# A change to a kernel

A Trainium2 kernel in raw Bass. Each change is traced through the code before it is run; then its result is given, and at the end why.

## The inputs

The reference program's inputs, by name, type and shape:

~~~text
x: float32 [32, 128, 128]
ctx_1024: float32 [32, 128, 128]
L0_attn_Wq: float32 [128, 1024]
L0_attn_Wk: float32 [128, 1024]
L0_attn_Wv: float32 [128, 1024]
L0_attn_Wo: float32 [1024, 128]
L0_attn_betas: float32 [1, 16, 1, 64]
L0_xattn_Wq: float32 [128, 128]
L0_xattn_Wk: float32 [128, 128]
L0_xattn_Wv: float32 [128, 128]
L0_ffn_Wg: float32 [128, 8]
L0_ffn_bg: float32 [8]
L0_ffn_W1: float32 [8, 128, 512]
L0_ffn_b1: float32 [8, 512]
L0_ffn_W2: float32 [8, 512, 128]
L0_ffn_b2: float32 [8, 128]
~~~

## The kernel

This version passes the check below. Parts that the changes do not touch are left out, as marked.

~~~python
from contextlib import ExitStack
import numpy as np
import concourse.bass as bass
from concourse import mybir
F32 = mybir.dt.float32
F32R = mybir.dt.float32r
U32 = mybir.dt.uint32
ALU = mybir.AluOpType
ACT = mybir.ActivationFunctionType
X = mybir.AxisListType.X
P = 128
B = 32
D = 128
H = 16
SEG = 2
L = 64
DK = 64
C = 16
J = L // H
HF = C * DK
BANK = 512
EPS = 1e-5
SM_SCALE = 1.0 / np.sqrt(DK)
E = 8
HID = 512
FT = HID // P
G = 4
NG = B // G
NT = B + E - 1
def shape_constants():
# ... lines 31 to 33 left out
    z_sum = np.concatenate([(head[:, None] == np.arange(odd, L // J, 2)[None, :]) & (seg[:, None] <= 1 - n)
                            for odd in range(2) for n in range(2)], axis=1).astype(np.float32)
# ... lines 36 to 48 left out
    def row(values):
        return np.tile(np.asarray(values, np.float32).reshape(1, -1), (P, 1))
# ... lines 51 to 60 left out
CONST_AT = {}
# ... lines 62 to 67 left out
NCONST = _at
def run_steps(eng, step, n, peeled=1):
    for i in range(peeled):
        step(i, 0, True, i > 0)
        step(i, 1, True, True)
    with eng.Fori(peeled, n // 2) as i:
        step(i, 0, True, True)
        step(i, 1, True, True)
    if n % 2:
        step(n // 2, 0, True, True)
    step(n // 2, n % 2, False, True)
def is_step(t, *values):
    return isinstance(t, int) and t in values
def norm_act(act, n, ready, sq_ready):
    act.wait_ge(ready, 3)
    act.activation(n["dev"][:, :], n["var"][:, :], ACT.Sqrt).then_inc(sq_ready, 1)
def norm_dve(dve, stats, n, ready, sq_ready):
    mean, var, rstd, tmp = (n[k][:, :] for k in ("mean", "var", "rstd", "tmp"))
    def col(c):
        return stats[:, :, c:c + 1].rearrange("p b o -> p (b o)")
# ... lines 88 to 92 left out
    dve.tensor_scalar(var, var, 1.0 / D, EPS, ALU.mult, ALU.add)
    dve.scalar_tensor_tensor(rstd, tmp, 0.25, tmp, ALU.mult, ALU.mult).then_inc(ready, 1)
    dve.wait_ge(ready, 2)
    dve.tensor_tensor(var, var, rstd, ALU.add).then_inc(ready, 1)
    dve.wait_ge(sq_ready, 1)
    dve.reciprocal(rstd, n["dev"][:, :]).then_inc(ready, 1)
    dve.wait_ge(ready, 4)
    dve.tensor_tensor(tmp, rstd, rstd, ALU.mult).then_inc(ready, 1)
    dve.wait_ge(ready, 5)
    dve.tensor_tensor(tmp, tmp, var, ALU.mult).then_inc(ready, 1)
    dve.wait_ge(ready, 6)
    dve.tensor_scalar(tmp, tmp, -0.5, 1.5, ALU.mult, ALU.add).then_inc(ready, 1)
    dve.wait_ge(ready, 7)
    dve.tensor_tensor(rstd, rstd, tmp, ALU.mult).then_inc(ready, 1)
    dve.wait_ge(ready, 8)
def attention_phase(nc, consts, const, r_all, stats, x, Wq, Wk, Wv, Wo, betas, scratch_qv, scratch_z):
    with ExitStack() as ctx:
        def sb(name, shape):
            return ctx.enter_context(nc.sbuf_tensor(name, shape, F32))
        def sem(name):
            return ctx.enter_context(nc.semaphore(name))
        def cst(name):
            return const[:, CONST_AT[name][0]:CONST_AT[name][1]]
        w_k, w_q, w_v = (ctx.enter_context(nc.sbuf_tensor(n, [P, 2, HF], F32R)) for n in ("w_k", "w_q", "w_v"))
        w_o = sb("w_o", [P, C // 2, D])
        xT = ctx.enter_context(nc.sbuf_tensor("xT", [P, B + 1, 2, P], F32R))
        x_cur = [ctx.enter_context(nc.sbuf_tensor(f"x_cur{i}", [P, 2, P], F32R)) for i in range(2)]
        gate = sb("gate", [SEG * H, DK])
        ungate = sb("ungate", [P, H, DK])
        qk_tok = sb("qk_tok", [P, C, 2 * DK])
        e_qk = sb("e_qk", [P, C, 2 * DK])
        qv_out = sb("qv_out", [P, C, 2 * DK])
        k_sum = sb("k_sum", [P, DK])
        z = sb("z", [SEG * H, DK])
        zg = sb("zg", [SEG * H, DK])
# ... lines 128 to 142 left out
        banks = [ctx.enter_context(nc.psum_tensor(f"bank{i}", [P, BANK], F32)) for i in range(6)]
        proj_bank, turn_bank, score_bank = banks[0:2], banks[2:4], banks[4:6]
        mix = ctx.enter_context(nc.psum_tensor("mix", [P, 2, BANK], F32))
        first_bank = [b[:, :] for b in banks] + [mix[:, 0, :], mix[:, 1, :]]
        qk_bank = score_bank + turn_bank
        XL = 4
        x_loaded = [sem(f"x_loaded{i}") for i in range(XL)]
        ident_loaded, const_loaded = sem("ident_loaded"), sem("const_loaded")
        wk_loaded, wq_loaded, wv_loaded, wo_loaded = (sem(n) for n in ("wk_loaded", "wq_loaded", "wv_loaded", "wo_loaded"))
# ... lines 152 to 156 left out
        k_evac, q_evac, v_evac = sem("k_evac"), sem("q_evac"), sem("v_evac")
        q_cut, k_cut, q_grown, k_grown = sem("q_cut"), sem("k_cut"), sem("q_grown"), sem("k_grown")
        sk_ready, sq_ready, k_summed = sem("sk_ready"), sem("sq_ready"), sem("k_summed")
        zc_ready, z_rec, z_ready = sem("zc_ready"), sem("z_rec"), sem("z_ready")
        stored_qv, stored_z, z_loaded = sem("stored_qv"), sem("stored_z"), sem("z_loaded")
# ... lines 162 to 171 left out
        out_ready, res_ready = sem("out_ready"), sem("res_ready")
        block = ctx.enter_context(nc.Block())
        @block.sync
        def _(sp):
# ... lines 176 to 181 left out
            for dst, w, ready in zip(raw, (Wk, Wq, Wv), (wk_loaded, wq_loaded, wv_loaded)):
                sp.dma_start(dst, w.rearrange("d (a b) -> d a b", b=P)).then_inc(ready, 16)
            sp.dma_start(const[:, rest], consts[:, rest]).then_inc(const_loaded, 16)
            sp.dma_start(w_o[:, :, :], Wo.rearrange("(c p) m -> p c m", p=P)).then_inc(wo_loaded, 16)
            def step(half, p, one, two):
                if not one:
                    return
                t = 2 * half + p
                sp.wait_ge(v_evac, t + 1)
                sp.wait_ge(sq_ready, 2 * t + 2)
                sp.dma_start(scratch_qv[bass.ds(t, 1)].rearrange("o p c e -> (o p) c e"), qv_out[:, :, :]).then_inc(stored_qv, 16)
                sp.wait_ge(stored_qv, 16 * (t + 1))
                for n in range(SEG):
                    src = scratch_qv[bass.ds(t, 1), n * L:(n + 1) * L]
                    sp.dma_start(pos_qv[p][n * L:(n + 1) * L, :, :],
                                 src.rearrange("o (h j) c e -> (o j c) h e", j=J)).then_inc(qv_loaded[p], 16)
                sp.wait_ge(z_ready, t + 1)
                sp.dma_start(scratch_z[bass.ds(t, 1)].rearrange("o two n i v -> (o two n i) v"), zg[:, :]).then_inc(stored_z, 16)
                if two:
                    sp.wait_ge(mem_evac, 4 * t)
                sp.wait_ge(stored_z, 16 * (t + 1))
                for odd in range(2):
                    sp.dma_start(zg_all[odd * L:(odd + 1) * L, :, :, :],
                                 scratch_z[bass.ds(t, 1), odd].to_broadcast([L, SEG, H // 2, DK])).then_inc(z_loaded, 16)
            run_steps(sp, step, B)
        @block.gpsimd
        def _(pool):
            by_parity = betas.rearrange("o (i two) q v -> two (o i) (q v)", two=2)
            for r in range(2 * SEG):
                pool.dma_start(gate[r * H // 2:(r + 1) * H // 2, :], by_parity[r // SEG]).then_inc(beta_loaded, 16)
            pool.dma_start(ungate[:, :, :], betas.rearrange("o h q v -> (o q) h v").to_broadcast([P, H, DK])).then_inc(beta_loaded, 16)
            def stage_x(t, p):
                if not is_step(t, 0, 1):
                    pool.wait_ge(v_proj, 2 * (t - 1))
                pool.tensor_copy(x_cur[p][:, :, :], xT[:, bass.ds(t, 1), :, :].rearrange("p o a c -> p (o a) c")).then_inc(x_staged, 1)
            pool.memset(xT[:, B:B + 1, :, :].bitcast(F32), 0.0).then_inc(x_pad, 1)
            pool.wait_ge(x_pad, 1)
            pool.wait_ge(xt_low, B // 4)
            stage_x(0, 0)
            def step(half, p, one, two):
                t = 2 * half + p
                if one:
                    stage_x(t + 1, 1 - p)
                if two:
                    q = 1 - p
                    u = t - 1
                    pool.wait_ge(sq_inv, t)
                    if not is_step(u, 0):
                        pool.wait_ge(ps_turned, 4 * u)
                    pool.tensor_tensor(ps[:, :, DK:], pos_qv[q][:, :, 0:DK],
                                       sq_rec[:, :].unsqueeze(2).to_broadcast([P, H, DK]), ALU.mult).then_inc(sqn_ready, 1)
                    if is_step(u, 0):
                        pool.wait_ge(gate_ready, 2)
                    if not is_step(u, 0):
                        pool.wait_ge(att_ready, 4 * u)
                    for n in range(SEG):
                        s = slice(n * L, (n + 1) * L)
                        pool.tensor_tensor(lhs[0:L, 1 - n, :, :], pos_qv[q][s, :, DK:], ungate[s, :, :], ALU.mult).then_inc(vg_ready, 1)
                        pool.wait_ge(vg_ready, 2 * u + n + 1)
                if one:
                    pool.wait_ge(sk_ready, 2 * t + 2)
                    if not is_step(t, 0):
                        pool.wait_ge(zc_ready, t)
                    for i, c in enumerate((8, 4, 2, 1)):
                        dst = e_qk[:, 0:c, DK:] if c > 1 else k_sum[:, :].unsqueeze(1)
                        pool.tensor_tensor(dst, e_qk[:, 0:c, DK:], e_qk[:, c:2 * c, DK:], ALU.add).then_inc(k_summed, 1)
                        pool.wait_ge(k_summed, 4 * t + i + 1)
                    for hh in range(2):
                        pool.wait_ge(row_inv, 2 * t + hh + 1)
                        if hh == 0 and not is_step(t, 0):
                            pool.wait_ge(ps_turned, 4 * t)
                        s = slice(8 * hh, 8 * hh + 8)
                        pool.tensor_tensor(ps[:, s, 0:DK], s_exp[:, s, :],
                                           row_rec[:, s].unsqueeze(2).to_broadcast([P, 8, L]), ALU.mult).then_inc(p_ready, 1)
            run_steps(pool, step, B)
        @block.tensor
        def _(pe):
            pe.wait_ge(ident_loaded, 16)
            for g in range(B // 4):
                if 4 * g % (B // XL) == 0:
                    pe.wait_ge(x_loaded[4 * g // (B // XL)], 16)
                for i in range(4):
                    last = pe.transpose(first_bank[g][:, i * P:(i + 1) * P], r_all[:, 4 * g + i, :], cst("ident"))
                last.then_inc(xt_ready, 1)
            def attend(w, n):
                if n == 0:
                    pe.wait_ge(vg_ready, 2 * w + 2)
                    pe.wait_ge(psT_evac, 4 * w + 4)
                    pe.wait_ge(mem_evac, 4 * w + 4)
                for h in range(H):
                    odd, at = h % 2, h // 2 * L
                    last = pe.matmul(mix[odd * DK:(odd + 1) * DK, n, at:at + L], lhs[:, 1 - n, h, :],
                                     psT[:, h, n * L:(n + 1) * L], start=True, stop=True)
                last.then_inc(att_ready, 2)
            def output(w):
                pe.wait_ge(att_evac, w + 1)
                for c in range(C // 2):
                    last = pe.matmul(proj_bank[1][:, 0:D], attT[:, c, :], w_o[:, c, :], start=(c == 0), stop=(c == C // 2 - 1))
                last.then_inc(out_ready, 1)
            def step(half, p, one, two):
# ... lines 282 to 286 left out
                def project(bank, w, hh, done):
                    for i, (a, b) in enumerate(((0, 0), (0, 1), (1, 0))):
                        last = pe.matmul(bank[hh][:, :], x_cur[p][:, a, :], w[:, b, hh * BANK:(hh + 1) * BANK],
                                         start=(i == 0), stop=(i == 2))
                    last.then_inc(done, 1)
                def turn_qk(f):
                    if f < 2 and not is_step(t, 0):
                        pe.wait_ge(shifted, 2 * t - 1 + f)
                    if f == 0:
                        pe.wait_ge(q_evac, 2 * t + 2)
                    if f >= 2:
                        pe.wait_ge(sq_ready, 2 * t + f - 1)
                    for i in range(4):
                        last = pe.transpose(qk_bank[f][:, i * P:(i + 1) * P], qk_tok[:, 4 * f + i, :], cst("ident"))
                    last.then_inc(turned, 1)
                def turn_ps(f):
                    if f >= 2:
                        pe.wait_ge(psT_evac, 4 * u + f - 1)
                    elif one:
                        pe.wait_ge(qT_evac, 4 * t + f + 3)
                        pe.wait_ge(kT_evac, 4 * t + f + 3)
                    else:
                        pe.wait_ge(psT_evac, 4 * u + f - 1)
                    if f == 0:
                        pe.wait_ge(sqn_ready, t)
                    if f % 2 == 0:
                        pe.wait_ge(p_ready, 2 * u + f // 2 + 1)
                    for i in range(4):
                        last = pe.transpose(turn_bank[f % 2][:, i * P:(i + 1) * P], ps[:, 4 * f + i, :], cst("ident"))
                    last.then_inc(ps_turned, 1)
                def remember(n):
                    if n == 0:
                        pe.wait_ge(qv_loaded[q], 32 * (hq + 1))
                        if not is_step(u, 0):
                            pe.wait_ge(att_evac, u)
                    k = (P, L)[n]
                    for h in range(H):
                        odd, at = h % 2, (h // 2 % 4 * 2 + n) * DK
                        last = pe.matmul(mix[odd * DK:(odd + 1) * DK, h // 8, at:at + DK], pos_qv[q][0:k, h, 0:DK],
                                         pos_qv[q][0:k, h, DK:], start=True, stop=True)
                    last.then_inc(mem_ready, 1)
                def score(hh):
                    if hh == 0:
                        pe.wait_ge(qT_evac, 4 * t + 4)
                        pe.wait_ge(kT_evac, 4 * t + 4)
                    for i in range(8):
                        if i == 0:
                            tok = J * 8 * hh
                            pe.matmul(score_bank[hh][:, 0:L], qT[:, tok:tok + 2 * J, :], kT[:, tok:tok + J, :],
                                      start=True, stop=True)
                        for n in range(1 if i == 0 else 0, SEG):
                            tok = n * L + J * (8 * hh + i)
                            last = pe.matmul(score_bank[hh][n * L:(n + 1) * L, i * L:(i + 1) * L],
                                             qT[:, tok:tok + J, :], kT[:, tok:tok + J, :], start=True, stop=True)
                    last.then_inc(scored, 1)
                if one:
                    pe.wait_ge(x_staged, t + 1)
                    if not is_step(t, 0):
                        pe.wait_ge(z_rec, t)
                    if is_step(t, 0):
                        pe.wait_ge(w_split, 2)
                    project(proj_bank, w_k, 0, k_proj)
                    if not is_step(t, 0):
                        pe.wait_ge(v_evac, t)
                    project(proj_bank, w_k, 1, k_proj)
                if three:
                    attend(t - 2, 0)
                for hh in range(2):
                    if is_step(t, 0):
                        pe.wait_ge(w_split, 4)
                    if one:
                        if is_step(t, 1):
                            pe.wait_ge(qT_evac, hh + 3)
                            pe.wait_ge(kT_evac, hh + 3)
                        elif not is_step(t, 0):
                            pe.wait_ge(psT_evac, 4 * t - 5 + hh)
                        project(turn_bank, w_q, hh, q_proj)
                for hh in range(2):
                    if is_step(t, 0):
                        pe.wait_ge(w_split, 6)
                    if one:
                        pe.wait_ge(k_evac, 2 * t + hh + 1)
                        pe.wait_ge(sk_ready, 2 * t + hh + 1)
                        project(proj_bank, w_v, hh, v_proj)
                    if three and hh == 0:
                        attend(t - 2, 1)
                if one:
                    for f in range(4):
                        turn_qk(f)
                if three:
                    if one:
                        pe.wait_ge(v_evac, t + 1)
                    else:
                        pe.wait_ge(res_ready, t - 2)
                    output(t - 2)
                if is_step(t, 0):
                    pe.wait_ge(const_loaded, 16)
                    pe.wait_ge(wo_loaded, 16)
                if two:
                    turn_ps(0)
                    turn_ps(1)
                    remember(0)
                    remember(1)
                if one:
                    score(0)
                    score(1)
                if one:
                    pe.wait_ge(k_summed, 4 * t + 4)
                    pe.wait_ge(v_evac, t + 1)
                    pe.matmul(proj_bank[0][0:SEG * H, 0:DK], cst("z_sum"), k_sum[:, :], start=True, stop=True).then_inc(zc_ready, 1)
                if two:
                    turn_ps(2)
                    turn_ps(3)
            run_steps(pe, step, B)
            for n in range(SEG):
                attend(B - 1, n)
            pe.wait_ge(res_ready, B - 1)
            output(B - 1)
        @block.scalar
        def _(act):
            for g in range(B // 4):
                act.wait_ge(xt_ready, g + 1)
                act.activation(xT[:, 4 * g:4 * g + 4, 0, :], first_bank[g].rearrange("p (b c) -> p b c", b=4), ACT.Copy).then_inc(xt_evac, 1)
            def exp_scores(b, hh):
                act.wait_ge(shifted, 2 * b + hh + 1)
                s = slice(8 * hh, 8 * hh + 8)
                act.activation(s_exp[:, s, :], s_exp[:, s, :], ACT.Exp, scale=float(SM_SCALE)).then_inc(exped, 1)
            def evac_att(w, i):
                if i == 0:
                    act.wait_ge(att_ready, 4 * w + 4)
                odd, odd_c = i // 2, i % 2
                src = mix[odd * DK:(odd + 1) * DK, :, :].rearrange("p n (t c two) -> p two c (n t)", c=C // 2, two=2)[:, odd_c]
                dst = attT[odd_c * DK:(odd_c + 1) * DK, :, :].rearrange("p c (g two j) -> p two c g j", two=2, j=J)[:, odd]
                last = act.activation(dst, src.rearrange("p c (g j) -> p c g j", j=J), ACT.Copy)
                if i == 3:
                    last.then_inc(att_evac, 1)
            def step(half, p, one, two):
# ... lines 424 to 426 left out
                def evac_qk(slot, hh):
# ... lines 428 to 432 left out
                    if hh == 0 and slot == 1 and not is_step(t, 0):
                        act.wait_ge(turned, 4 * t)
                        act.wait_ge(sq_ready, 2 * t)
                        act.wait_ge(k_summed, 4 * t)
                    act.activation(e_qk[:, c, s], bank, ACT.Relu, scale=-1.0).then_inc(cut, 1)
                    act.activation(qk_tok[:, c, s], bank, ACT.Copy).then_inc(evac, 1)
                    act.wait_ge(cut, 2 * t + hh + 1)
                    act.activation(e_qk[:, c, s], e_qk[:, c, s], ACT.Exp, scale=-1.0).then_inc(grown, 1)
                if one:
                    evac_qk(1, 0)
# ... lines 443 to 449 left out
                for hh in range(2):
                    if one:
# ... lines 452 to 456 left out
                        if hh == 1:
                            last.then_inc(v_evac, 1)
                    if three:
                        evac_att(t - 2, 2 * hh)
                        evac_att(t - 2, 2 * hh + 1)
                if is_step(t, 0):
                    act.wait_ge(beta_loaded, 16 * (2 * SEG + 1))
                    act.activation(gate[:, :], gate[:, :], ACT.Tanh, scale=0.5).then_inc(tanh_ready, 1)
                    act.activation(ungate[:, :, :], ungate[:, :, :], ACT.Tanh, scale=0.5).then_inc(tanh_ready, 1)
                if one:
# ... lines 467 to 472 left out
                def evac_ps(f):
                    act.wait_ge(ps_turned, 4 * u + f + 1)
                    if f == 0 and not is_step(u, 0):
                        act.wait_ge(att_ready, 4 * u)
                    act.activation(psT[:, 4 * f:4 * f + 4, :], turn_bank[f % 2][:, :].rearrange("p (h s) -> p h s", h=4),
                                   ACT.Copy).then_inc(psT_evac, 1)
# ... lines 479 to 492 left out
        def _(dve):
            def split_w(i):
                w = (w_k, w_q, w_v)[i]
                flat = raw[i].rearrange("p a b -> p (a b)")
                dve.wait_ge((wk_loaded, wq_loaded, wv_loaded)[i], 16)
                dve.tensor_copy(w[:, 0, :], flat).then_inc(w_split, 1)
                dve.wait_ge(w_split, 2 * i + 1)
                dve.tensor_tensor(w[:, 1, :], flat, w[:, 0, :].bitcast(F32), ALU.subtract).then_inc(w_split, 1)
# ... lines 501 to 504 left out
            for i in range(3):
                split_w(i)
            def residual(b):
                dve.wait_ge(out_ready, b + 1)
                rb = r_all[:, bass.ds(b, 1), :].rearrange("p o d -> p (o d)")
                dve.tensor_tensor(rb, proj_bank[1][:, 0:D], rb, ALU.add).then_inc(res_ready, 1)
                dve.wait_ge(res_ready, b + 1)
                dve.wait_ge(gate_ready, 2)
                dve.bn_stats(stats[:, bass.ds(b, 1), :].rearrange("p o d -> p (o d)"), rb)
            def step(half, p, one, two):
# ... lines 515 to 518 left out
                def evac_k(f):
                    dve.wait_ge(turned, 4 * t + f + 1)
                    if f == 0 and not is_step(t, 0):
                        dve.wait_ge(scored, 2 * t)
                    dve.tensor_copy(kT[:, :, 4 * f:4 * f + 4],
                                    qk_bank[f][DK:, :].rearrange("p (c s) -> p s c", c=4)).then_inc(kT_evac, 1)
                def evac_memory(f):
                    if f == 0:
                        dve.wait_ge(mem_ready, 2 * t)
                        dve.wait_ge(z_loaded, 32 * t)
                        if not is_step(u, 0):
                            dve.wait_ge(att_ready, 4 * u)
                    g, odd = f // 2, f % 2
                    dst = lhs[DK:, :, 8 * g:8 * g + 8, :].rearrange("p n (i two) k -> p two i n k", two=2)[:, odd]
                    dve.tensor_tensor(dst, mix[odd * DK:(odd + 1) * DK, g, :].rearrange("p (i n k) -> p i n k", n=SEG, i=4),
                                      zg_all[odd * DK:(odd + 1) * DK, :, 4 * g:4 * g + 4, :].rearrange("p n i k -> p i n k"),
                                      ALU.mult).then_inc(mem_evac, 1)
                if two:
                    dve.wait_ge(qv_loaded[q], 32 * (hq + 1))
# ... lines 538 to 540 left out
                    dve.wait_ge(sq_summed, t)
                    dve.reciprocal(sq_rec[:, :], sq_sum[:, :]).then_inc(sq_inv, 1)
                if one:
                    for hh in range(2):
                        c = slice(8 * hh, 8 * hh + 8)
                        dve.wait_ge(k_grown, 2 * t + hh + 1)
                        dve.scalar_tensor_tensor(e_qk[:, c, DK:], proj_bank[hh][:, :].rearrange("p (c k) -> p c k", c=8), 0.0,
                                                 e_qk[:, c, DK:], ALU.max, ALU.add).then_inc(sk_ready, 1)
                if one:
                    if not is_step(t, 0):
                        dve.wait_ge(stored_qv, 16 * t)
                    if not is_step(t, 0, 1):
                        dve.wait_ge(sqn_ready, t - 1)
                    for hh in range(2):
                        c = slice(8 * hh, 8 * hh + 8)
                        dve.wait_ge(q_grown, 2 * t + hh + 1)
                        dve.scalar_tensor_tensor(qv_out[:, c, 0:DK], turn_bank[hh][:, :].rearrange("p (c k) -> p c k", c=8), 0.0,
                                                 e_qk[:, c, 0:DK], ALU.max, ALU.add).then_inc(sq_ready, 1)
                    for f in range(4):
                        evac_k(f)
                if not is_step(t, 0, 1):
                    residual(t - 2)
                if one:
                    if is_step(t, 0):
                        dve.wait_ge(tanh_ready, 2)
                        dve.tensor_scalar(ungate[:, :, :], ungate[:, :, :], -0.5, 0.5, ALU.mult, ALU.add).then_inc(gate_ready, 1)
                        dve.tensor_scalar(gate[:, :], gate[:, :], 0.5, 0.5, ALU.mult, ALU.add).then_inc(gate_ready, 1)
                        dve.wait_ge(gate_ready, 2)
                if two:
                    evac_memory(0)
                    evac_memory(1)
                    evac_memory(2)
                    evac_memory(3)
                if one:
                    for hh in range(2):
                        s = slice(8 * hh, 8 * hh + 8)
                        bank = score_bank[hh][:, :].rearrange("p (h t) -> p h t", h=8)
                        dve.wait_ge(scored, 2 * t + hh + 1)
                        dve.tensor_reduce(s_max[:, s], bank, X, ALU.max).then_inc(maxed, 1)
                        dve.wait_ge(maxed, 2 * t + hh + 1)
                        if not is_step(t, 0):
                            dve.wait_ge(p_ready, 2 * t - 1 + hh)
                        dve.tensor_tensor(s_exp[:, s, :], bank, s_max[:, s].unsqueeze(2).to_broadcast([P, 8, L]),
                                          ALU.subtract).then_inc(shifted, 1)
                    dve.wait_ge(zc_ready, t + 1)
                    if not is_step(t, 0):
                        dve.wait_ge(z_ready, t)
                    dve.reciprocal(z[:, :], proj_bank[0][0:SEG * H, 0:DK]).then_inc(z_rec, 1)
                    dve.wait_ge(z_rec, t + 1)
                    if not is_step(t, 0):
                        dve.wait_ge(stored_z, 16 * t)
                    dve.tensor_tensor(zg[:, :], z[:, :], gate[:, :], ALU.mult).then_inc(z_ready, 1)
                    for hh in range(2):
                        s = slice(8 * hh, 8 * hh + 8)
                        dve.wait_ge(exped, 2 * t + hh + 1)
                        dve.tensor_reduce(row_sum[:, s], s_exp[:, s, :], X, ALU.add).then_inc(row_summed, 1)
                        dve.wait_ge(row_summed, 2 * t + hh + 1)
                        dve.reciprocal(row_rec[:, s], row_sum[:, s]).then_inc(row_inv, 1)
            run_steps(dve, step, B)
            residual(B - 1)
def retention_phase(nc, const, r_all, stats, ctx_in, Wq, Wk, Wv, preload, sorted_x):
    with ExitStack() as ctx:
        def sb(name, shape):
            return ctx.enter_context(nc.sbuf_tensor(name, shape, F32))
        def sem(name):
            return ctx.enter_context(nc.semaphore(name))
        def cst(name):
            return const[:, CONST_AT[name][0]:CONST_AT[name][1]]
        def four(ap):
            return ap.unsqueeze(1).to_broadcast([P, G, P])
# ... lines 611 to 623 left out
        bank = {n: ctx.enter_context(nc.psum_tensor(f"r_{n}", [P, BANK], F32)) for n in names}
# ... lines 625 to 632 left out
        v_done, v_evac = sem("v_done"), sem("rv_evac")
# ... lines 634 to 641 left out
            def step(half, p, one, two):
                t = 2 * half + p
                if one:
                    if not is_step(t, 0, 1):
                        sp.wait_ge(cx_turned, t - 1)
                    sp.dma_start(cx[p][:, :, :], ctx_in[bass.ds(G * t, G)].rearrange("b p d -> p b d")).then_inc(cx_loaded[p], 16)
# ... lines 648 to 654 left out
        def _(pool):
            pool.memset(padding[:, :, :], 0.0).then_inc(padded, 1)
            pool.wait_ge(padded, 1)
            pool.tensor_copy(padding[:, :, D:].rearrange("p t o -> p (t o)"), cst("spare_row")).then_inc(padded, 1)
            def step(half, p, one, two):
                t = 2 * half + p
                if one:
                    pool.wait_ge(x1_ready, t + 1)
                    pool.tensor_copy(r_all[:, bass.ds(G * t, G), :], x1[p][:, :, :]).then_inc(x1_kept, 1)
                    pool.wait_ge(scaled, 4 * t + 2)
                    if not is_step(t, 0, 1):
                        pool.wait_ge(scored, t - 1)
                    pool.tensor_tensor(qh[p][:, :, :], q_cos[:, :, :], q_sin[:, :, :], ALU.add).then_inc(qh_ready, 1)
                    pool.wait_ge(scaled, 4 * t + 4)
                    pool.tensor_tensor(kh[p][:, :, :], k_cos[:, :, :], k_sin[:, :, :], ALU.add).then_inc(kh_ready, 1)
            run_steps(pool, step, NG)
        @block.tensor
        def _(pe):
            def step(half, p, one, two):
# ... lines 674 to 677 left out
                if one:
# ... lines 679 to 685 left out
                    if not is_step(t, 0):
                        pe.wait_ge(v_evac, t)
                    for i in range(G):
                        last = pe.transpose(bank["x1t"][:, i * P:(i + 1) * P], x1[p][:, i, :], cst("ident"))
# ... lines 690 to 698 left out
                if one:
# ... lines 700 to 703 left out
                    for n, (name, w, src) in enumerate((("q", wq, x1T), ("qr", wq_rot, x1T), ("k", wk, cxT), ("kr", wk_rot, cxT))):
# ... lines 705 to 708 left out
                        pe.matmul(bank[name][:, :], w[:, :], src[:, :, :].rearrange("p g t -> p (g t)"),
                                  start=True, stop=True).then_inc(projected, 1)
                    for i in range(G):
                        last = pe.matmul(bank["x1t"][:, i * P:(i + 1) * P], cxT[:, i, :], wv[:, :], start=True, stop=True)
                    last.then_inc(v_done, 1)
                if two:
                    pe.wait_ge(decayed, u + 1)
                    pe.wait_ge(v_evac, u + 1)
                    if not is_step(t, 1):
                        pe.wait_ge(r_ready, u)
# ... lines 719 to 723 left out
        def _(act):
            norm_act(act, norm, dev_in, dev_out)
            def step(half, p, one, two):
                t = 2 * half + p
                if one:
# ... lines 729 to 735 left out
                    if not is_step(t, 0, 1):
                        act.wait_ge(out_done, t - 1)
                    act.activation(vh[p][:, :, :], bank["x1t"][:, :].rearrange("p (g t) -> p g t", g=G), ACT.Copy).then_inc(v_evac, 1)
            run_steps(act, step, NG)
        @block.vector
        def _(dve):
            norm_dve(dve, stats, norm, dev_in, dev_out)
            dve.wait_ge(w_loaded, 48)
            for w, rot in ((wq, wq_rot), (wk, wk_rot)):
                pairs = w[:, :].rearrange("p (i two) -> p i two", two=2)
                turned = rot[:, :].rearrange("p (i two) -> p i two", two=2)
                dve.tensor_scalar(turned[:, :, 0:1], pairs[:, :, 1:2], -1.0, None, ALU.mult).then_inc(rot_ready, 1)
                dve.tensor_copy(turned[:, :, 1:2], pairs[:, :, 0:1]).then_inc(rot_ready, 1)
            def residual(w):
                dve.wait_ge(out_done, w + 1)
                dve.wait_ge(x1_kept, w + 1)
                rb = r_all[:, bass.ds(G * w, G), :]
                dve.tensor_tensor(rb, bank["out"][:, :].rearrange("p (g t) -> p g t", g=G), rb, ALU.add).then_inc(r_ready, 1)
                dve.wait_ge(r_ready, w + 1)
                dve.wait_ge(w_loaded, 48)
                for i in range(G):
                    dve.bn_stats(stats[:, bass.ds(G * w + i, 1), :].rearrange("p o d -> p (o d)"),
                                 r_all[:, bass.ds(G * w + i, 1), :].rearrange("p o d -> p (o d)"))
            def step(half, p, one, two):
# ... lines 760 to 772 left out
                if two:
# ... lines 774 to 776 left out
                    dve.tensor_tensor(sc[:, :, :], bank["score"][:, :].rearrange("p (g t) -> p g t", g=G), four(cst("decay")),
                                      ALU.mult).then_inc(decayed, 1)
                if one:
                    for n, (name, table, dst) in enumerate((("q", "qcos", q_cos), ("qr", "qsin", q_sin),
                                                            ("k", "kcos", k_cos), ("kr", "ksin", k_sin))):
                        dve.wait_ge(projected, 4 * t + n + 1)
                        if not is_step(t, 0):
                            dve.wait_ge(qh_ready if n < 2 else kh_ready, t)
                        dve.tensor_tensor(dst[:, :, :], bank[name][:, :].rearrange("p (g t) -> p g t", g=G), four(cst(table)),
                                          ALU.mult).then_inc(scaled, 1)
            run_steps(dve, step, NG)
            residual(NG - 1)
def gate_phase(nc, const, r_all, x2_row, stats, top, tile_expert, biases, Wg, bg, b1, sorted_x):
    with ExitStack() as ctx:
        def sb(name, shape):
            return ctx.enter_context(nc.sbuf_tensor(name, shape, F32))
        def sem(name):
            return ctx.enter_context(nc.semaphore(name))
        def cst(name):
            return const[:, CONST_AT[name][0]:CONST_AT[name][1]]
        wg, bg_rep = sb("wg", [P, E]), sb("bg_rep", [P, E])
# ... lines 798 to 806 left out
        after, expert_f = sb("after", [P, NT, E - 1]), sb("expert_f", [P, NT])
        row_of, place_f = sb("row_of", [P, B, E]), sb("place_f", [P, B])
        place = ctx.enter_context(nc.sbuf_tensor("place", [P, B], U32))
        b1_bank = ctx.enter_context(nc.psum_tensor("b1_bank", [P, BANK], F32))
        rank_bank = ctx.enter_context(nc.psum_tensor("rank_bank", [P, 2, B, E], F32))
        turn = [ctx.enter_context(nc.psum_tensor(f"g_turn{i}", [P, BANK], F32)) for i in range(2)]
        logit_bank = [ctx.enter_context(nc.psum_tensor(f"g_logit{i}", [P, BANK], F32)) for i in range(2)]
# ... lines 814 to 821 left out
        def _(sp):
            sp.dma_start(wg[:, :], Wg).then_inc(w_loaded, 16)
            sp.dma_start(bg_rep[:, :], bg.rearrange("(o e) -> o e", o=1).to_broadcast([P, E])).then_inc(w_loaded, 16)
            sp.dma_start(b1_rows[:, :], b1.rearrange("e (f p) -> (e f) p", p=P)).then_inc(w_loaded, 16)
        @block.tensor
        def _(pe):
            pe.wait_ge(w_loaded, 48)
            pe.transpose(b1_bank[:, 0:E * FT], b1_rows[:, :], cst("ident")[0:E * FT, 0:E * FT]).then_inc(b1_turned, 1)
            def step(half, p, one, two):
                t = 2 * half + p
# ... lines 832 to 850 left out
            pe.matmul(rank_bank[:, 0, :, :].rearrange("p b e -> p (b e)"), cst("below"), flat, start=True, stop=True)
            pe.matmul(rank_bank[:, 1, :, :].rearrange("p b e -> p (b e)"), cst("ones"), flat, start=True, stop=True).then_inc(ranked, 1)
        @block.scalar
        def _(act):
            norm_act(act, norm, dev_in, dev_out)
            def step(half, p, one, two):
                t = 2 * half + p
                if one:
                    act.wait_ge(x2_turned, t + 1)
                    if not is_step(t, 0, 1):
                        act.wait_ge(gated, t - 1)
                    act.activation(x2T[p][:, :, :], turn[p][:, :].rearrange("p (g t) -> p g t", g=G), ACT.Copy).then_inc(x2T_evac, 1)
            run_steps(act, step, NG)
            act.wait_ge(done, 2)
            act.activation(ex[:, :, :], logits[:, :, :], ACT.Exp).then_inc(exp_done, 1)
        @block.gpsimd
        def _(pool):
            def step(half, p, one, two):
                t = 2 * half + p
                if one:
                    pool.wait_ge(x2_ready, t + 1)
                    pool.tensor_copy(x2_row[:, bass.ds(G * t, G), 0:D], x2[p][:, :, :]).then_inc(x2_kept, 1)
            run_steps(pool, step, NG)
            pool.tensor_copy(x2_row[:, :, D:].rearrange("p b o -> p (b o)"), cst("token_row")).then_inc(x2_kept, 1)
            pool.wait_ge(x2_kept, NG + 1)
            pool.wait_ge(placed, 1)
# ... lines 877 to 881 left out
        def _(dve):
# ... lines 883 to 886 left out
            def add_bias(w, p):
                dve.wait_ge(gated, w + 1)
                dve.tensor_tensor(logits[:, bass.ds(G * w, G), :], logit_bank[p][:, 0:G * E].rearrange("p (g e) -> p g e", e=E),
                                  bg_rep[:, :].unsqueeze(1).to_broadcast([P, G, E]), ALU.add).then_inc(logit_ready, 1)
            def step(half, p, one, two):
                t = 2 * half + p
# ... lines 893 to 905 left out
            def bc(t):
                return t[:, :].unsqueeze(2).to_broadcast([P, B, E])
# ... lines 908 to 914 left out
            dve.wait_ge(done, 3)
            dve.reciprocal(inv[:, :], total[:, :]).then_inc(done, 1)
            dve.wait_ge(done, 4)
            dve.tensor_tensor(ex[:, :, :], ex[:, :, :], bc(inv), ALU.mult).then_inc(done, 1)
            dve.wait_ge(done, 5)
            dve.tensor_reduce(top[:, :], ex[:, :, :], X, ALU.max).then_inc(done, 1)
            dve.wait_ge(done, 6)
            dve.tensor_tensor(hot[:, :, :], ex[:, :, :], bc(top), ALU.is_equal).then_inc(done, 1)
            dve.wait_ge(done, 7)
            dve.tensor_scalar(hot[:, :, :], hot[:, :, :], -float(E), float(E), ALU.mult, ALU.add).then_inc(done, 1)
            dve.wait_ge(done, 8)
            dve.tensor_tensor(hot[:, :, :], hot[:, :, :], iota, ALU.add).then_inc(done, 1)
# ... lines 927 to 970 left out
def expert_phase(nc, const, w1, w2, biases, tile_expert, sorted_x, y_rows):
    with ExitStack() as ctx:
        def sb(name, shape):
            return ctx.enter_context(nc.sbuf_tensor(name, shape, F32))
        def sem(name):
            return ctx.enter_context(nc.semaphore(name))
        def two(name, shape):
            return [sb(f"{name}{i}", shape) for i in range(2)]
        def banks(name):
            return [ctx.enter_context(nc.psum_tensor(f"{name}{i}", [P, BANK], F32)) for i in range(2)]
# ... lines 981 to 985 left out
        row = [ctx.enter_context(nc.sbuf_tensor(f"row{i}", [P, 1], U32)) for i in range(2)]
# ... lines 987 to 996 left out
        def expert_of(eng, t):
            return eng.value_load(tile_expert[0:1, bass.ds(t, 1)], min_val=0, max_val=E - 1)
        @block.sync
        def _(sp):
            rows = sorted_x.rearrange("(t p) d -> p t d", p=P)
            for i, ready in enumerate(x_loaded):
                a, z = cuts[i], cuts[i + 1]
                sp.dma_start(xs[:, a:z, :], rows[:, a:z, :]).then_inc(ready, 16)
# ... lines 1005 to 1029 left out
            def turn(t, p):
                pe.wait_ge(x_staged, t + 1)
                if not is_step(t, 0, 1):
                    pe.wait_ge(xT_evac, t - 1)
                pe.transpose(turn_bank[p][:, 0:P], x_cur[p][:, :], ident).then_inc(turned, 1)
# ... lines 1035 to 1063 left out
            def stage_x(t, p):
                if not is_step(t, 0, 1):
                    act.wait_ge(turned, t - 1)
                    act.wait_ge(x_loaded[0], 16)
                act.activation(x_cur[p][:, :], xs[:, bass.ds(t, 1), 0:D].rearrange("p o d -> p (o d)"), ACT.Copy).then_inc(x_staged, 1)
            def stage_b(t, p):
                e = expert_of(act, t)
                if not is_step(t, 0, 1):
                    act.wait_ge(y_added, t - 1)
                    act.wait_ge(x_loaded[0], 16)
                act.activation(b_cur[p][:, :], biases[:, bass.ds(e, 1), :].rearrange("p o d -> p (o d)"), ACT.Copy).then_inc(b_staged, 1)
# ... lines 1075 to 1101 left out
            def stage_w1(t, p):
                e = expert_of(dve, t)
                if not is_step(t, 0, 1):
                    dve.wait_ge(hid, 2 * (t - 1))
                dve.tensor_copy(w1_cur[p][:, :], w1[:, bass.ds(e, 1), :].rearrange("p o d -> p (o d)")).then_inc(w1_staged, 1)
            def evac(t, p):
                dve.wait_ge(turned, t + 1)
                dve.tensor_copy(xT[p][:, :], turn_bank[p][:, 0:P]).then_inc(xT_evac, 1)
# ... lines 1110 to 1127 left out
def finish_phase(nc, r_all, x2_row, stats, top, y_rows, out):
    with ExitStack() as ctx:
        def sb(name, shape):
            return ctx.enter_context(nc.sbuf_tensor(name, shape, F32))
        def sem(name):
            return ctx.enter_context(nc.semaphore(name))
# ... lines 1134 to 1143 left out
        def normalise(eng, g, done):
            for b in range(G * g, G * g + G):
                last = eng.tensor_scalar(o[:, b, :], r_all[:, b, :], norm["mean"][:, b:b + 1], norm["rstd"][:, b:b + 1],
                                         ALU.subtract, ALU.mult)
            last.then_inc(done, 1)
        @block.sync
        def _(sp):
            for g in range(NG):
                b = G * g
                sp.dma_start(y_tok[:, b:b + G, :], y_rows[b * P:(b + G) * P, :].rearrange("(b p) d -> p b d", p=P)).then_inc(y_loaded[g], 16)
            ready = {o_ready: 0, o_ready_pool: 0}
            for g in range(NG):
                by = o_ready_pool if g in pool_norms else o_ready
                ready[by] += 1
                sp.wait_ge(by, ready[by])
                sp.dma_start(out[G * g:G * g + G].rearrange("b p d -> p b d"), o[:, G * g:G * g + G, :]).then_inc(stored, 16)
            sp.wait_ge(stored, 16 * NG)
        @block.scalar
        def _(act):
            norm_act(act, norm, dev_in, dev_out)
        @block.gpsimd
        def _(pool):
            for n, g in enumerate(pool_adds):
                s = slice(G * g, G * g + G)
                pool.wait_ge(y_loaded[g], 16)
                pool.tensor_tensor(y_tok[:, s, :], y_tok[:, s, :], top[:, s].unsqueeze(2).to_broadcast([P, G, D]), ALU.mult).then_inc(scaled, 1)
                pool.wait_ge(scaled, n + 1)
                pool.tensor_tensor(r_all[:, s, :], y_tok[:, s, :], x2_row[:, s, 0:D], ALU.add).then_inc(added_pool, 1)
            pool.wait_ge(dev_in, 8)
            for g in pool_norms:
                normalise(pool, g, o_ready_pool)
# ... lines 1175 to 1197 left out
def build(nc, x, context, Wq, Wk, Wv, Wo, betas, xWq, xWk, xWv, Wg, bg, W1, b1, W2, b2, consts, out):
    with ExitStack() as ctx:
        const = ctx.enter_context(nc.sbuf_tensor("const", [P, NCONST], F32))
        r_all = ctx.enter_context(nc.sbuf_tensor("r_all", [P, B, D], F32))
        stats = ctx.enter_context(nc.sbuf_tensor("stats", [P, B, 6], F32))
        scratch_qv = nc.dram_tensor("scratch_qv", (B, P, C, 2 * DK), F32, kind="Internal").ap()
        scratch_z = nc.dram_tensor("scratch_z", (B, 2, SEG, H // 2, DK), F32, kind="Internal").ap()
        sorted_x = nc.dram_tensor("sorted_x", (NT * P, D + 1), F32, kind="Internal").ap()
        y_rows = nc.dram_tensor("y_rows", ((B + NT) * P, D), F32, kind="Internal").ap()
        attention_phase(nc, consts, const, r_all, stats, x, Wq, Wk, Wv, Wo, betas, scratch_qv, scratch_z)
        w1 = ctx.enter_context(nc.sbuf_tensor("w1", [P, E, HID], F32))
        w2 = ctx.enter_context(nc.sbuf_tensor("w2", [P, E, FT, D], F32))
        biases = ctx.enter_context(nc.sbuf_tensor("biases", [P, E, FT + D], F32))
        top = ctx.enter_context(nc.sbuf_tensor("top", [P, B], F32))
        tile_expert = ctx.enter_context(nc.sbuf_tensor("tile_expert", [P, NT], U32))
# ... lines 1213 to 1216 left out
        x2_row = ctx.enter_context(nc.sbuf_tensor("x2_row", [P, B, D + 1], F32))
# ... lines 1218 to 1220 left out
_NAMES = ["x", "ctx_1024", "L0_attn_Wq", "L0_attn_Wk", "L0_attn_Wv", "L0_attn_Wo", "L0_attn_betas",
          "L0_xattn_Wq", "L0_xattn_Wk", "L0_xattn_Wv", "L0_ffn_Wg", "L0_ffn_bg", "L0_ffn_W1", "L0_ffn_b1",
          "L0_ffn_W2", "L0_ffn_b2"]
def kernel(**inputs):
# ... lines 1225 to 1230 left out
    for name in _NAMES:
        a = _np.ascontiguousarray(inputs[name])
        arrays[f"in_{name}_dram"] = a
        args.append(nc.dram_tensor(f"in_{name}_dram", a.shape, _mybir.dt.from_np(a.dtype), kind="ExternalInput").ap())
    a = shape_constants()
    arrays["in_consts_dram"] = a
    args.append(nc.dram_tensor("in_consts_dram", a.shape, _mybir.dt.from_np(a.dtype), kind="ExternalInput").ap())
    args.append(nc.dram_tensor("out_0_dram", (B, P, D), F32, kind="ExternalOutput").ap())
# ... lines 1239 to 1242 left out
~~~

## The check

Each version is built for the chip and then run in the instruction-level simulator with its race detector on. The run must end, and the outputs must be finite and agree with the reference within bounds. A version can fail by a data race, a semaphore race, a deadlock, NaN or inf, wrong values, a read of memory that it has not written, or a refusal by the build. The simulator fills memory that was never written with NaN and refuses most reads of bytes that still belong to an earlier tile.

## Change 1, to the kernel above

~~~diff
--- before.py
+++ after.py
@@ -230,6 +230,15 @@
                         pool.wait_ge(ps_turned, 4 * u)
                     pool.tensor_tensor(ps[:, :, DK:], pos_qv[q][:, :, 0:DK],
                                        sq_rec[:, :].unsqueeze(2).to_broadcast([P, H, DK]), ALU.mult).then_inc(sqn_ready, 1)
+                if one:
+                    pool.wait_ge(sk_ready, 2 * t + 2)
+                    if not is_step(t, 0):
+                        pool.wait_ge(zc_ready, t)
+                    for i, c in enumerate((8, 4, 2, 1)):
+                        dst = e_qk[:, 0:c, DK:] if c > 1 else k_sum[:, :].unsqueeze(1)
+                        pool.tensor_tensor(dst, e_qk[:, 0:c, DK:], e_qk[:, c:2 * c, DK:], ALU.add).then_inc(k_summed, 1)
+                        pool.wait_ge(k_summed, 4 * t + i + 1)
+                if two:
                     if is_step(u, 0):
                         pool.wait_ge(gate_ready, 2)
                     if not is_step(u, 0):
@@ -239,13 +248,6 @@
                         pool.tensor_tensor(lhs[0:L, 1 - n, :, :], pos_qv[q][s, :, DK:], ungate[s, :, :], ALU.mult).then_inc(vg_ready, 1)
                         pool.wait_ge(vg_ready, 2 * u + n + 1)
                 if one:
-                    pool.wait_ge(sk_ready, 2 * t + 2)
-                    if not is_step(t, 0):
-                        pool.wait_ge(zc_ready, t)
-                    for i, c in enumerate((8, 4, 2, 1)):
-                        dst = e_qk[:, 0:c, DK:] if c > 1 else k_sum[:, :].unsqueeze(1)
-                        pool.tensor_tensor(dst, e_qk[:, 0:c, DK:], e_qk[:, c:2 * c, DK:], ALU.add).then_inc(k_summed, 1)
-                        pool.wait_ge(k_summed, 4 * t + i + 1)
                     for hh in range(2):
                         pool.wait_ge(row_inv, 2 * t + hh + 1)
                         if hh == 0 and not is_step(t, 0):
@@ -348,6 +350,8 @@
                     project(proj_bank, w_k, 0, k_proj)
                     if not is_step(t, 0):
                         pe.wait_ge(v_evac, t)
+                    if not is_step(t, 0, 1, 2):
+                        pe.wait_ge(res_ready, t - 2)
                     project(proj_bank, w_k, 1, k_proj)
                 if three:
                     attend(t - 2, 0)
@@ -373,31 +377,32 @@
                 if one:
                     for f in range(4):
                         turn_qk(f)
+                if is_step(t, 0):
+                    pe.wait_ge(const_loaded, 16)
+                    pe.wait_ge(wo_loaded, 16)
+                if two:
+                    turn_ps(0)
+                    turn_ps(1)
+                if one:
+                    pe.wait_ge(k_summed, 4 * t + 4)
+                    pe.wait_ge(v_evac, t + 1)
+                    pe.matmul(proj_bank[0][0:SEG * H, 0:DK], cst("z_sum"), k_sum[:, :], start=True, stop=True).then_inc(zc_ready, 1)
+                if two:
+                    remember(0)
+                    remember(1)
                 if three:
                     if one:
                         pe.wait_ge(v_evac, t + 1)
                     else:
                         pe.wait_ge(res_ready, t - 2)
                     output(t - 2)
-                if is_step(t, 0):
-                    pe.wait_ge(const_loaded, 16)
-                    pe.wait_ge(wo_loaded, 16)
-                if two:
-                    turn_ps(0)
-                    turn_ps(1)
-                    remember(0)
-                    remember(1)
                 if one:
                     score(0)
                     score(1)
-                if one:
-                    pe.wait_ge(k_summed, 4 * t + 4)
-                    pe.wait_ge(v_evac, t + 1)
-                    pe.matmul(proj_bank[0][0:SEG * H, 0:DK], cst("z_sum"), k_sum[:, :], start=True, stop=True).then_inc(zc_ready, 1)
                 if two:
                     turn_ps(2)
                     turn_ps(3)
-            run_steps(pe, step, B)
+            run_steps(pe, step, B, peeled=2)
             for n in range(SEG):
                 attend(B - 1, n)
             pe.wait_ge(res_ready, B - 1)
@@ -558,19 +563,28 @@
                                                  e_qk[:, c, 0:DK], ALU.max, ALU.add).then_inc(sq_ready, 1)
                     for f in range(4):
                         evac_k(f)
-                if not is_step(t, 0, 1):
-                    residual(t - 2)
                 if one:
                     if is_step(t, 0):
                         dve.wait_ge(tanh_ready, 2)
                         dve.tensor_scalar(ungate[:, :, :], ungate[:, :, :], -0.5, 0.5, ALU.mult, ALU.add).then_inc(gate_ready, 1)
                         dve.tensor_scalar(gate[:, :], gate[:, :], 0.5, 0.5, ALU.mult, ALU.add).then_inc(gate_ready, 1)
                         dve.wait_ge(gate_ready, 2)
+                if one:
+                    dve.wait_ge(zc_ready, t + 1)
+                    if not is_step(t, 0):
+                        dve.wait_ge(z_ready, t)
+                    dve.reciprocal(z[:, :], proj_bank[0][0:SEG * H, 0:DK]).then_inc(z_rec, 1)
+                    dve.wait_ge(z_rec, t + 1)
+                    if not is_step(t, 0):
+                        dve.wait_ge(stored_z, 16 * t)
+                    dve.tensor_tensor(zg[:, :], z[:, :], gate[:, :], ALU.mult).then_inc(z_ready, 1)
                 if two:
                     evac_memory(0)
                     evac_memory(1)
                     evac_memory(2)
                     evac_memory(3)
+                if not is_step(t, 0, 1):
+                    residual(t - 2)
                 if one:
                     for hh in range(2):
                         s = slice(8 * hh, 8 * hh + 8)
@@ -582,14 +596,6 @@
                             dve.wait_ge(p_ready, 2 * t - 1 + hh)
                         dve.tensor_tensor(s_exp[:, s, :], bank, s_max[:, s].unsqueeze(2).to_broadcast([P, 8, L]),
                                           ALU.subtract).then_inc(shifted, 1)
-                    dve.wait_ge(zc_ready, t + 1)
-                    if not is_step(t, 0):
-                        dve.wait_ge(z_ready, t)
-                    dve.reciprocal(z[:, :], proj_bank[0][0:SEG * H, 0:DK]).then_inc(z_rec, 1)
-                    dve.wait_ge(z_rec, t + 1)
-                    if not is_step(t, 0):
-                        dve.wait_ge(stored_z, 16 * t)
-                    dve.tensor_tensor(zg[:, :], z[:, :], gate[:, :], ALU.mult).then_inc(z_ready, 1)
                     for hh in range(2):
                         s = slice(8 * hh, 8 * hh + 8)
                         dve.wait_ge(exped, 2 * t + hh + 1)
~~~

### Trace

1. Hunks in order.
 - Pool: the `k_summed` tree (`e_qk`, `k_sum`, waits `sk_ready`, `zc_ready`) moves from after the `vg_ready` products to between `sqn_ready` and them.
 - PE start: new `pe.wait_ge(res_ready, t - 2)` before the second K projection, skipped for t = 0, 1, 2.
 - PE middle: the const waits, `turn_ps(0/1)`, the `z_sum` matmul into `proj_bank[0]`, `remember`, then `output(t - 2)` into `proj_bank[1]`, then `score`.
 - PE loop: `peeled=2`.
 - DVE: the z block (`z_rec`, `z_ready`) moves before `evac_memory`, and `residual(t - 2)` moves after it.

2. Names in the Pool move. `q` and `u` are set in the first `if two` and used in the second; both blocks have the same condition in one call. At t=0, of the sqn, tree and vg blocks only the tree runs, waiting `sk_ready` 2. At t=1: sqn, tree to `k_summed` 8, then vg. `k_sum` is overwritten after `zc_ready` t, the previous matmul. ACT's next write of the k half of `e_qk` waits `k_summed, 4 * t`. These guards travel with the block.

3. Is `proj_bank[1]` still safe? The old order put `residual(t-3)` before `z_rec` t, so PE's `z_rec` wait covered its read. That cover is gone.
 - t=2: no output has been issued before the K projection.
 - t=3: `output(0)` came in step 2; the wait is `res_ready` 1, exactly residual(0).
 - t=10: last output was w=7; the wait is 8, which is residual(7).
 - t=32: no projection; `output(30)` waits `res_ready` 30, covering residual(29). The tail `output(31)` waits 31.

 Within a step, `output` waits `v_evac` t+1, so ACT has finished reading. The new wait closes the gap.

4. Does the peeled form match? Integers t=0..3 are unrolled and `Fori(2, 16)` covers 4..31; then step(16, 0, False, True) is t=32. In the old form t=2 would be symbolic and the skip would not apply: the wait would be `res_ready` 0, which is harmless. The definitions of `three`, `u` and `hq` on PE are left out. The printed waits take integers: at t=2 `psT_evac` is 3 and 4, against 4 made in step 1.

5. `proj_bank[0]`: the matmul waits `v_evac` t+1, and the next K projection waits `z_rec`. DVE reads this bank while PE goes to `mix`, `proj_bank[1]` and the score banks, so no collision arises there. `z_sum` is in `const`: the `const_loaded` wait at t=0 is above the matmul, and `wo_loaded` precedes the first output.

6. What else did a late `z_rec` imply to PE? Score-bank reads: `turn_qk` waits `shifted` 2t-1+f itself. `mix`: `attend` waits `mem_evac` 4w+4. Turn banks: `psT_evac` 4t-5+hh, and `turn_ps` waits `qT_evac` and `kT_evac`. All are explicit.

7. What did a late `z_ready` imply to SP? `zg_all` reload at t waits `mem_evac` 4t, all four reads of the old value. `zg` rewrite waits `stored_z` 16t. `pos_qv[p]` reload at t needs the readers of t-2 finished. `sq_ready` 2t+2 follows `sqn_ready` t-1. `v_evac` t+1 follows the second V projection, issued after `attend(t-2, 1)`, which needs `vg_ready` 2(t-2)+2; `remember` of t-2 was in PE step t-1. The Trainium skill states that matmuls start and complete in program order, so the chain holds and does not use `z_ready`.

8. Can the order lock? DVE step t waits `zc_ready` t+1 before `evac_memory`.
 - PE needs `turn_ps(0/1)`: `kT_evac` 4t+4 is earlier on DVE; `p_ready` belongs to Pool step t-1; `sqn_ready` t needs `sq_inv` t, early on DVE.
 - `k_summed` needs `sk_ready`, also early on DVE, and no longer waits for vg's `att_ready`.
 - `v_evac` needs `attend(t-2)`, whose `mem_evac` is from DVE step t-1.
 - `stored_z` 16t is SP step t-1, which needs `mem_evac` 4(t-1), done.
 - `evac_memory` needs `remember`, which needs `qv_loaded` from step t-1 and `att_evac` u from ACT's step t. `residual` needs `output`, which needs neither `evac_memory` nor the new z.

 PE's new wait at t needs residual(t-3) in DVE step t-1, whose output is already issued. No cycle appears. Some ACT lines are left out; they are unchanged.

9. `attT`: ACT rewrites it after `att_ready` 4w+4; `output(w-1)` in the previous step precedes those attends on PE, so in-order completion covers the later output position. The z block at t=0 reads `gate` after `gate_ready` 2.

10. Weighing: no fault was followed to an end. The riskiest access is the K projection into `proj_bank[1]` against `residual`, closed by `pe.wait_ge(res_ready, t - 2)`. A pass is forecast, with the left-out ACT lines as the remaining doubt.

Verdict before the run: it passes the check (chance of passing: 90 in 100).

### Result

The version passed the check. It also gave the right result on a Trainium2 chip.

## Why change 1 passed

A near version failed with a data race:

~~~text
PsumBankConflict: PSUM bank conflict (core 0): PE WRITE(bank1) and the earlier DVE READ(bank1) both use PSUM bank 1, partitions 0-31, and nothing orders them: the earlier instruction is DVE instruction #75 and engine PE is only synchronized with DVE instructions through #69.
Prior Instruction I-1721 : DVE TensorTensor out=[dt.float32@r_all_set:R[DVE_tmp_1728][[4096, 128], [1, 128]]] in=[dt.float32@bank1_set:[[512, 128], [1, 128]], dt.float32@r_all_set:R[DVE_tmp_1728][[4096, 128], [1, 128]]] op=AluOpType.add  update:S[res_ready]++1
[cut]
~~~

From that version to this one:

~~~diff
--- before.py
+++ after.py
@@ -351,4 +351,6 @@
                     if not is_step(t, 0):
                         pe.wait_ge(v_evac, t)
+                    if not is_step(t, 0, 1, 2):
+                        pe.wait_ge(res_ready, t - 2)
                     project(proj_bank, w_k, 1, k_proj)
                 if three:
@@ -401,5 +403,5 @@
                     turn_ps(2)
                     turn_ps(3)
-            run_steps(pe, step, B)
+            run_steps(pe, step, B, peeled=2)
             for n in range(SEG):
                 attend(B - 1, n)
~~~

The weakest place was `proj_bank[1]`, printed as bank1. The residual's `tensor_tensor` reads it, and the next step's second K projection overwrites it.

In the kernel before the change, `residual(t - 2)` stood before the z block. PE's `z_rec` wait for t therefore also covered residual(t-3). Moving the z block ahead of `residual` drops that cover.

The added `pe.wait_ge(res_ready, t - 2)` restores it. At t=3 it needs value 1, which residual(0) makes. At t=10 it needs 8, which residual(7) makes.

The near version lacks this wait. Its message names the residual: a DVE add reading bank1 and `r_all`, incrementing `res_ready`. It is DVE instruction #75, while PE is synchronized only through #69. The PE instruction is cut off; likely it is that K projection.

The rule comes from the message and the Trainium skill's PSUM page: two engines must not touch one bank and quadrant unordered. The skill says the hardware does not arbitrate, so the near version would risk a collision error and wrong data on a chip (not run).

`peeled=2` makes t=2 an integer, so the skip applies there. With `peeled=1` that wait would ask for 0. Whether the wait alone suffices was not run.

The trace in hindsight. Step 3 decided it: it names the lost cover and the line that replaces it, and its values 1, 8, 30 and 31 recount correctly.

Step 8 has one false link: "`stored_z` 16t is SP step t-1, which needs `mem_evac` 4(t-1)". In that step the `scratch_z` store is issued before `sp.wait_ge(mem_evac, 4 * t)`. It needs only the preceding step's wait, 4(t-2). The real dependency is weaker, so the finding of no cycle stands.

Steps 4 and 8 leaned on left-out lines, the PE definitions and ACT's order. The passing run settles for this build that no deadlock or detected race arises there; the correct chip result agrees.

To carry over. When a block that signals a semaphore moves ahead of another read on the same engine, list which PSUM reads its waiters had relied on through program order, and check that each next writer of those banks is still ordered after the read, for instance by a wait that covers it.
